# A change to a kernel

A Trainium2 kernel in Tile for eight cores. Each change is traced through the code before it is run; then its result is given, and at the end why.

## The inputs

From the reference program:

~~~python
kernel_name = 'mk_conv_preact_d4_conv_nchw256_f1c7cb'
~~~

The reference program's inputs, by name, type and shape, before any split over the cores:

~~~text
x: bfloat16 [4, 256, 56, 56]
L0_conv_reduce_w: bfloat16 [64, 256]
L0_conv_reduce_b: bfloat16 [64]
L0_conv_span_w: bfloat16 [784, 64]
L0_conv_span_b: bfloat16 [784]
L1_conv_w1: bfloat16 [256, 256, 3, 3]
L1_conv_g1: bfloat16 [256]
L1_conv_b1: bfloat16 [256]
L1_conv_rm1: bfloat16 [256]
L1_conv_rv1: bfloat16 [256]
L1_conv_w2: bfloat16 [256, 256, 3, 3]
L1_conv_g2: bfloat16 [256]
L1_conv_b2: bfloat16 [256]
L1_conv_rm2: bfloat16 [256]
L1_conv_rv2: bfloat16 [256]
L2_conv_w1: bfloat16 [64, 256]
L2_conv_bn1_gamma: bfloat16 [64]
L2_conv_bn1_beta: bfloat16 [64]
L2_conv_bn1_mean: bfloat16 [64]
L2_conv_bn1_var: bfloat16 [64]
L2_conv_w2: bfloat16 [784, 64]
L2_conv_b2: bfloat16 [784]
L2_conv_bn2_gamma: bfloat16 [256]
L2_conv_bn2_beta: bfloat16 [256]
L2_conv_bn2_mean: bfloat16 [256]
L2_conv_bn2_var: bfloat16 [256]
L3_conv_W: bfloat16 [256, 256]
L3_conv_b: bfloat16 [256]
~~~

## The kernel

This version passes the check below.

~~~python
import numpy as np
import ml_dtypes
import concourse.bass as bass
from concourse import mybir
from concourse.libnrt import PhysicalAddress, get_dma_mask_from_physical, logical_to_physical_core_id
BF = mybir.dt.bfloat16
F32 = mybir.dt.float32
ACT = mybir.ActivationFunctionType
OP = mybir.AluOpType
AX = mybir.AxisListType.X
POOL = mybir.EngineType.Pool
GROUPS = [list(range(8))]
H = W = 56
R = 28
NPX = R * W
def input_shard_spec():
    return {"x": (("core_a", "core_b"), None, None, None)}
def _tables():
    bf = ml_dtypes.bfloat16
    p = np.arange(128)
    cf = np.zeros((128, 130), np.float32)
    cf[:, 0] = (p // 16) % 2 == 0
    cf[:, 1] = (p // 16) % 2 == 1
    cf[:, 2:130] = (p[:, None] // 8 == p[None, :] // 8) / (8.0 * H * W)
    core = np.zeros((8, 128, 2), np.float32)
    for r in range(8):
        core[r, :, 0] = r % 2
        core[r, :, 1] = 1 - r % 2
    ident = np.eye(128, dtype=np.float32).astype(bf)
    k = np.arange(56)
    ang = 2 * np.pi * ((k[:, None] * k[None, :]) % 56) / 56
    cs = np.zeros((120, 112), np.float32)
    for e in range(2):
        cs[64 * e:64 * e + 56] = np.concatenate([np.cos(ang), np.sin(ang)], 1)
    cs = cs.astype(bf)
    rows = np.zeros((2, 128, 28), np.float32)
    for s in range(2):
        for e in range(2):
            y = np.concatenate([2 * np.arange(14) + e + 28 * s, 2 * np.arange(14) + e + 28 * (1 - s)])
            rows[s, 32 * e:32 * e + 28] = np.cos(ang[y, 28 * s:28 * s + 28])
            rows[s, 64 + 32 * e:64 + 32 * e + 28] = -np.sin(ang[y, 28 * s:28 * s + 28])
    return cf, core, ident, cs, rows.astype(bf)
def _phys(logical):
    return logical_to_physical_core_id(logical, 0, trn_type="TRN2")
def _route(arm, logical):
    ph = _phys(logical)
    pa = PhysicalAddress.from_phys(ph)
    return dict(pid=pa.pnc, routing_id=pa.rid, dma_engine_mask=get_dma_mask_from_physical(int(arm) % 128, ph))
def kernel(tc, ins, outs):
    nc = tc.nc
    out = outs[0]
    x = ins["x"]
    t_cf, t_core, t_id, t_cs, t_rows = _tables()
    d_cf = nc.inline_tensor(t_cf, name="tab_cf")
    d_core = nc.inline_tensor(t_core, name="tab_core")
    d_id = nc.inline_tensor(t_id, name="tab_id")
    d_cs = nc.inline_tensor(t_cs, name="tab_cs")
    d_rows = nc.inline_tensor(t_rows, name="tab_rows")
    pid = nc.sync.partition_id()
    half = pid % 2
    with (
        tc.sbuf_pool(name="keep", bufs=1) as kp,
        tc.sbuf_pool(name="tmp", bufs=3) as tp,
        tc.psum_pool(name="ps", bufs=1) as pp,
    ):
        def psum_tr():
            return pp.tile([128, 1024], BF, name="tr", tag="pb", bufs=2)
        def psum_a():
            return pp.tile([128, 2, 512], F32, name="pa", tag="pa", bufs=3)
        def psum_b():
            return pp.tile([128, 512], F32, name="pb", tag="pb", bufs=2)
        xres = kp.tile([128, 2, NPX], BF, name="xres")
        for ct in range(2):
            xc = x[0, 128 * ct:128 * ct + 128, :, :].rearrange("c h w -> c (h w)")
            nc.sync.dma_start(out=xres[:, ct, :], in_=xc[:, bass.ds(half * NPX, NPX)])
        xh0 = kp.tile([128, 2, 6 * W], BF, name="xh0")
        nc.scalar.dma_start(out=xh0[:], in_=x[0, :, 25:31, :].rearrange("(t p) h w -> p t (h w)", p=128))
        ident = kp.tile([128, 128], BF, name="ident")
        nc.scalar.dma_start(out=ident[:], in_=d_id[:, :])
        core = kp.tile([128, 2], F32, name="core")
        nc.sync.dma_start(out=core[:], in_=d_core[bass.ds(pid, 1), :, :].rearrange("o p f -> (o p) f"))
        cf = kp.tile([128, 130], F32, name="cf")
        sm, tmk = core[:, 0:1], core[:, 1:2]
        me, mo = cf[:, 0:1], cf[:, 1:2]
        warm = kp.tile([128, 1], F32, name="warm")
        nc.vector.memset(warm[:], 1.0)
        nc.scalar.activation(out=warm[:], in_=warm[:], func=ACT.Sqrt)
        def load_inv(pre, red, span, bias):
            r = kp.tile([64, 256], BF, name=pre + "_r")
            nc.scalar.dma_start(out=r[:], in_=ins[red][:, :])
            s = kp.tile([98, 8, 64], BF, name=pre + "_s")
            nc.scalar.dma_start(out=s[:], in_=ins[span][:, :].rearrange("(t p) c -> p t c", p=98))
            b = kp.tile([65, 784], BF, name=pre + "_b", tag="span_b")
            nc.scalar.dma_start(out=b[64:65, :], in_=ins[bias][:].rearrange("(o c) -> o c", o=1))
            T = kp.tile([128, 16, 136], BF, name=pre + "_T", tag="inv_T")
            nc.vector.memset(T[:], 0.0)
            rT = kp.tile([128, 2, 64], BF, name=pre + "_rT")
            return dict(r=r, s=s, b=b, T=T, rT=rT)
        def prep_inv(d):
            ps = psum_tr()
            for ct in range(2):
                nc.tensor.transpose(ps[:, 64 * ct:64 * ct + 64], d["r"][:, 128 * ct:128 * ct + 128], ident[0:64, 0:64])
            nc.vector.tensor_copy(out=d["rT"][:].rearrange("p a b -> p (a b)"), in_=ps[:, 0:128])
            ps2 = psum_tr()
            for t in range(8):
                nc.tensor.transpose(ps2[0:64, 98 * t:98 * t + 98], d["s"][:, t, :], ident[0:98, 0:98])
            Tv = d["T"][:, :, 21:21 + 98].rearrange("p g (y x) -> p g y x", x=14)
            for t in range(2):
                gs = slice(8 * t, 8 * t + 8)
                nc.vector.tensor_copy(out=Tv[0:64, gs, :, 0:7], in_=ps2[0:64, 392 * t:392 * t + 392].rearrange("p (g y x) -> p g y x", y=7, x=7))
                nc.vector.tensor_copy(out=Tv[64:65, gs, :, 0:7], in_=d["b"][64:65, 392 * t:392 * t + 392].rearrange("p (g y x) -> p g y x", y=7, x=7))
        i0 = load_inv("L0", "L0_conv_reduce_w", "L0_conv_span_w", "L0_conv_span_b")
        nc.sync.dma_start(out=cf[:], in_=d_cf[:, :])
        rb0 = kp.tile([64, 1], BF, name="rb0")
        nc.sync.dma_start(out=rb0[:], in_=ins["L0_conv_reduce_b"][:].rearrange("(c o) -> c o", o=1))
        xn = kp.tile([128, 2, 34, 62], BF, name="xn")
        for ct in range(2):
            nc.gpsimd.memset(xn[:, ct, :, 0:3], 0.0)
            nc.gpsimd.memset(xn[:, ct, :, 59:62], 0.0)
        h65 = kp.tile([128, NPX], BF, name="h65")
        nc.vector.memset(h65[64:128, :], 0.0)
        nc.vector.memset(h65[64:65, :], 1.0)
        cs = kp.tile([120, 112], BF, name="cs")
        rows = kp.tile([128, 28], BF, name="rows")
        w3T = kp.tile([128, 2, 256], BF, name="w3T")
        ones = kp.tile([128, 120], BF, name="ones")
        mimg = kp.tile([120, 32], BF, name="mimg")
        rowsx = xn[:].rearrange("p a b c -> p (a b c)")[:, 0:3584].rearrange("p (a b) -> p a b", b=128)
        mid = kp.tile([128, 4 * 8 * 784], BF, name="mid")
        wT = [mid[:, 4608 * i:4608 * i + 4608].rearrange("p (c t o) -> p c t o", c=2, t=9) for i in range(2)]
        x1n = mid[:, 9216:12928].rearrange("p (c h w) -> p c h w", c=2, w=58)
        h1 = mid[:, 12928:16408].rearrange("p (c h w) -> p c h w", c=2, w=58)
        wraw = [mid[:, 16408 + 2304 * i:16408 + 2304 * i + 2304].rearrange("p (a b) -> p a b", b=9) for i in range(2)]
        w3 = mid[:, 22584:23096].rearrange("p (a b) -> p a b", a=2)
        nc.vector.memset(mid[:, 22584:], 0.0)
        for ct in range(2):
            for t in (x1n, h1):
                nc.gpsimd.memset(t[:, ct, :, 0:1], 0.0)
                nc.gpsimd.memset(t[:, ct, :, 57:58], 0.0)
        def conv_weights(i, wr, act):
            k = 0
            for ot in range(2):
                for ct in range(2):
                    for t0, n in ((0, 8), (8, 1)):
                        ps = psum_tr()
                        for t in range(n):
                            nc.tensor.transpose(ps[:, 128 * t:128 * t + 128], wr[ot][:, 128 * ct:128 * ct + 128, t0 + t], ident[:])
                        e = nc.scalar.copy if k in act else nc.vector.tensor_copy
                        k += 1
                        e(out=wT[i][:, ct, t0:t0 + n, 128 * ot:128 * ot + 128], in_=ps[:, 0:128 * n].rearrange("p (t o) -> p t o", o=128))
        def load_conv_weights(wn, wr):
            for ot in range(2):
                (nc.scalar if ot else nc.sync).dma_start(out=wr[ot].rearrange("p a b -> p (a b)"),
                                   in_=ins[wn][128 * ot:128 * ot + 128, :, :, :].rearrange("o c h w -> o (c h w)"))
        def exchange(parts, name):
            with tc.collective(replica_groups=GROUPS, shared_outs=[p[0] for p in parts], sems=len(parts), alternate_barrier_sems=True) as cc:
                for arm in tc.SwitchCoreId([POOL], n=128):
                    to = _route(arm, arm.logical ^ 1)
                    assert bin(to["dma_engine_mask"]).count("1") == 16
                    for sem, (dst, src) in zip(cc.sems, parts):
                        cc.remote_dma(dst, src(arm.logical % 2), remote_sem=sem, **to)
                for sem, (dst, src) in zip(cc.sems, parts):
                    cc.wait_inc(sem, 16, acquire=[dst])
        def coeffs(mine, theirs):
            g = psum_b()
            nc.tensor.matmul(g[:, 0:4], cf[:, 2:130], mine, start=True, stop=False)
            nc.tensor.matmul(g[:, 0:4], cf[:, 2:130], theirs, start=False, stop=True)
            gv = g[:, 0:4].rearrange("p (a b) -> p a b", b=2)
            ab = tp.tile([128, 2, 6], F32, name="ab")
            sq = tp.tile([128, 2, 2], F32, name="sq")
            nc.scalar.activation(out=sq[:, :, 0], in_=gv[:, :, 0], func=ACT.Square)
            nc.vector.scalar_tensor_tensor(out=sq[:, :, 1], in0=gv[:, :, 1], scalar=1e-5, in1=sq[:, :, 0], op0=OP.add, op1=OP.subtract)
            nc.scalar.activation(out=sq[:, :, 1], in_=sq[:, :, 1], func=ACT.Sqrt)
            nc.vector.reciprocal(out=ab[:, :, 0], in_=sq[:, :, 1])
            nc.vector.scalar_tensor_tensor(out=ab[:, :, 1], in0=gv[:, :, 0], scalar=-1.0, in1=ab[:, :, 0], op0=OP.mult, op1=OP.mult)
            return ab
        def halo_coeffs(ab):
            nc.vector.tensor_scalar(out=ab[:, :, 2:4], in0=ab[:, :, 0:2], scalar1=sm, scalar2=None, op0=OP.mult)
            nc.vector.tensor_scalar(out=ab[:, :, 4:6], in0=ab[:, :, 0:2], scalar1=tmk, scalar2=None, op0=OP.mult)
        def affine(dst, src, ab, ct, k):
            nc.vector.tensor_scalar(out=dst, in0=src, scalar1=ab[:, ct, k:k + 1], scalar2=ab[:, ct, k + 1:k + 2], op0=OP.mult, op1=OP.add)
        def img(t, ct, r0, n):
            return t[:, ct, r0 * W:(r0 + n) * W].rearrange("p (h w) -> p h w", w=W)
        def normalize(dst, p0, ab, nh, top, bot, pieces):
            for r0, n in pieces:
                for ct in range(2):
                    affine(dst[:, ct, nh + r0:nh + r0 + n, p0:p0 + W], img(xres, ct, r0, n), ab, ct, 0)
            halo_coeffs(ab)
            for ct in range(2):
                affine(dst[:, ct, 0:nh, p0:p0 + W], top(ct), ab, ct, 2)
                affine(dst[:, ct, nh + R:, p0:p0 + W], bot(ct), ab, ct, 4)
        sums = [kp.tile([128, 2, 2], F32, name=f"sums{i}") for i in range(4)]
        theirs = [kp.tile([128, 6], F32, name=f"theirs{i}") for i in range(4)]
        def flat4(t):
            return t[:].rearrange("p a b -> p (a b)")
        for ct in range(2):
            junk = mid[:, 4608:4608 + 1568]
            nc.vector.tensor_scalar(out=junk, in0=xres[:, ct, :], scalar1=1.0, scalar2=0.0, op0=OP.mult, op1=OP.add, accum_out=sums[0][:, ct, 0:1])
            junk = mid[:, 4608 + 1568 * (ct + 1):4608 + 1568 * (ct + 2)] if ct == 0 else mid[:, 21016:21016 + 1568]
            nc.scalar.activation(out=junk, in_=xres[:, ct, :], func=ACT.Square, accum_out=sums[0][:, ct, 1:2])
        exchange([(theirs[0][:, 0:4], lambda s: flat4(sums[0]))], "x0")
        load_conv_weights("L1_conv_w1", wraw)
        prep_inv(i0)
        conv_weights(0, wraw, (0, 3, 4, 7))
        ab = coeffs(flat4(sums[0]), theirs[0][:, 0:4])
        normalize(xn, 3, ab, 3, lambda ct: img(xh0, ct, 0, 3), lambda ct: img(xh0, ct, 3, 3), ((0, R),))
        def involution(ip, d, hfun, epilogue, acc, dve):
            xT = ip.tile([124, 17, 256], BF, name="xT", tag="xT")
            k = 0
            for p0, n in ((2, 4), (6, 4), (10, 4), (14, 3), (0, 2)):
                ps = psum_tr()
                for i in range(n):
                    for ct in range(2):
                        nc.tensor.transpose(ps[0:124, 256 * i + 128 * ct:256 * i + 128 * ct + 128],
                                            xn[:, ct, 2 * (p0 + i):2 * (p0 + i) + 2, :].rearrange("p a b -> p (a b)"), ident[:])
                e = (nc.scalar.copy, nc.vector.tensor_copy)[k % 2]
                k += 1
                e(out=xT[:, p0:p0 + n, :].rearrange("p a b -> p (a b)"), in_=ps[0:124, 0:256 * n])
            Xp = ip.tile([112, 7, 14, 256], BF, name="Xp", tag="Xp")
            k = 0
            for bx in range(7):
                for yi in range(8):
                    q = (nc.sync, nc.gpsimd)[k % 2]
                    k += 1
                    s0 = (yi % 2) * 62 + 8 * bx
                    q.dma_start(out=Xp[14 * yi:14 * yi + 14, bx, :, :], in_=xT[s0:s0 + 14, yi // 2:yi // 2 + 14, :])
            for c in range(4):
                ps = psum_b()
                for ct in range(2):
                    nc.tensor.matmul(ps[0:64, 0:392], d["rT"][:, ct, :], xn[:, ct, 3 + 7 * c:10 + 7 * c, 3:59], start=(ct == 0), stop=(ct == 1))
                hfun(h65[0:64, 392 * c:392 * c + 392], ps[0:64, 0:392])
            hv = h65[:].rearrange("p (by po bx xo) -> p po xo by bx", by=14, po=2, bx=7)
            A = [ip.tile([112, 98, 128], BF, name=f"A{ct}", tag=f"A{ct}") for ct in range(2)]
            cnt = [0]
            late = []
            nc.vector.memset(acc[:], 0.0)
            def gen(g):
                for po in range(2):
                    ps = psum_a()
                    for xo in range(8):
                        w0 = 21 - (14 * po + xo)
                        nc.tensor.matmul(ps[0:112, xo // 4, 98 * (xo % 4):98 * (xo % 4) + 98], d["T"][:, g, w0:w0 + 112], hv[:, po, xo, :, :], start=True, stop=True)
                    e = nc.vector.tensor_copy if cnt[0] % 9 in dve else nc.scalar.copy
                    cnt[0] += 1
                    c0 = 16 * (g % 8) + 8 * po
                    e(out=A[g // 8][:, :, c0:c0 + 8].rearrange("p n (b q) -> p n b q", b=2), in_=ps[0:112, :, 0:392].rearrange("p b (q n) -> p n b q", q=4))
            def main(bx, ct):
                ps = psum_b()
                pv = ps[:, 0:448].rearrange("p (b c) -> p b c", c=32)
                for by in range(14):
                    for st in range(4):
                        nc.tensor.matmul(pv[32 * st:32 * st + 32, by, :], Xp[:, bx, by, 128 * ct + 32 * st:128 * ct + 32 * st + 32],
                                         A[ct][:, 7 * by + bx, 32 * st:32 * st + 32], start=True, stop=True)
                r = xres[:, ct, :].rearrange("p (h w) -> p h w", w=W)[:, :, 8 * bx:8 * bx + 8]
                epilogue(bx, ct, pv[:, :, 0:16], pv[:, :, 16:32], r)
                while late:
                    late.pop(0)()
                if bx in (1, 3, 5, 6):
                    b0 = bx - bx % 2
                    v = xres[:, ct, :].rearrange("p (h w) -> p h w", w=W)[:, :, 8 * b0:8 * bx + 8]
                    def square():
                        t3 = tp.tile([128, 28, 16], BF, name="et3")
                        nc.scalar.activation(out=t3[:, :, 0:8 * (bx - b0 + 1)], in_=v, func=ACT.Square, accum_out=acc[:, ct, 1, b0 // 2:b0 // 2 + 1])
                    late.append(square)
            for g in range(8):
                gen(g)
            for i in range(8):
                gen(8 + i)
                if i:
                    main(i - 1, 0)
            for bx in range(7):
                main(bx, 1)
            while late:
                late.pop(0)()
        def rows8(t):
            return t[:].rearrange("p b (o x) -> p (b o) x", x=8)
        with tc.sbuf_pool(name="inv", bufs=1) as ip:
            def h0(o, i):
                nc.scalar.activation(out=o, in_=i, func=ACT.Identity, bias=rb0[:, 0:1], scale=1.0)
            acc1 = kp.tile([128, 2, 2, 7], F32, name="acc1")
            def ep0(bx, ct, pe, po, r):
                t = tp.tile([128, 14, 16], F32, name="et")
                nc.scalar.activation(out=t[:], in_=pe, func=ACT.Identity, scale=me)
                t2 = tp.tile([128, 14, 16], BF, name="et2")
                nc.vector.scalar_tensor_tensor(out=t2[:], in0=po, scalar=mo, in1=t[:], op0=OP.mult, op1=OP.add, accum_out=acc1[:, ct, 0, bx:bx + 1])
                nc.vector.tensor_tensor(out=r, in0=rows8(t2), in1=r, op=OP.add)
            involution(ip, i0, h0, ep0, acc1, (1, 3, 5, 7))
            def finish_stats(i, acc, carry):
                nc.vector.tensor_reduce(out=flat4(sums[i]), in_=acc, op=OP.add, axis=AX)
                if carry is not None:
                    nc.vector.tensor_tensor(out=sums[i][:, :, 0], in0=sums[i][:, :, 0], in1=carry[:, :, 0], op=OP.add)
            halo = kp.tile([128, 2, 3 * W], BF, name="halo")
            def halo_parts(nh):
                n = nh * W
                return [(halo[:, ct, 0:n], lambda s, ct=ct: xres[:, ct, 0:n] if s else xres[:, ct, NPX - n:NPX]) for ct in range(2)]
            finish_stats(1, acc1[:].rearrange("p a b c -> p (a b) c"), sums[0])
            exchange(halo_parts(2) + [(theirs[1][:, 0:4], lambda s: flat4(sums[1]))], "x1")
            ab = coeffs(flat4(sums[1]), theirs[1][:, 0:4])
            hr = lambda ct: img(halo, ct, 0, 2)
            normalize(x1n, 1, ab, 2, hr, hr, ((0, 16), (16, 12)))
            names = ["L1_conv_g1", "L1_conv_g2", "L2_conv_bn1_gamma", "L2_conv_bn2_gamma",
                     "L1_conv_b1", "L1_conv_b2", "L2_conv_bn1_beta", "L2_conv_bn2_beta",
                     "L1_conv_rm1", "L1_conv_rm2", "L2_conv_bn1_mean", "L2_conv_bn2_mean",
                     "L1_conv_rv1", "L1_conv_rv2", "L2_conv_bn1_var", "L2_conv_bn2_var", "L3_conv_b"]
            NP_ = len(names)
            prow = kp.tile([NP_, 256], BF, name="prow")
            nc.gpsimd.memset(prow[:], 0.0)
            for i, n in enumerate(names):
                L = ins[n].shape[0]
                nc.gpsimd.dma_start(out=prow[i:i + 1, 0:L], in_=ins[n][:].rearrange("(o c) -> o c", o=1))
            par = kp.tile([128, 2, NP_], F32, name="par")
            psp = psum_tr()
            for ct in range(2):
                nc.tensor.transpose(psp[:, 32 * ct:32 * ct + NP_], prow[:, 128 * ct:128 * ct + 128], ident[0:NP_, 0:NP_])
            nc.vector.tensor_copy(out=par[:], in_=psp[:, 0:64].rearrange("p (a b) -> p a b", b=32)[:, :, 0:NP_])
            bn = kp.tile([128, 2, 2, 4], F32, name="bn")
            bt = kp.tile([128, 2, 4], F32, name="bt")
            nc.vector.tensor_scalar(out=bt[:], in0=par[:, :, 12:16], scalar1=1e-5, scalar2=None, op0=OP.add)
            nc.scalar.activation(out=bt[:], in_=bt[:], func=ACT.Sqrt)
            nc.vector.reciprocal(out=bt[:], in_=bt[:])
            nc.vector.tensor_tensor(out=bn[:, :, 0, :], in0=bt[:], in1=par[:, :, 0:4], op=OP.mult)
            nc.vector.tensor_tensor(out=bt[:], in0=par[:, :, 8:12], in1=bn[:, :, 0, :], op=OP.mult)
            nc.vector.tensor_tensor(out=bn[:, :, 1, :], in0=par[:, :, 4:8], in1=bt[:], op=OP.subtract)
            bn4e = kp.tile([128, 2, 2], F32, name="bn4e")
            nc.vector.tensor_scalar(out=bn4e[:, :, 0], in0=bn[:, :, 0, 3], scalar1=me, scalar2=None, op0=OP.mult)
            nc.vector.tensor_scalar(out=bn4e[:, :, 1], in0=bn[:, :, 0, 3], scalar1=mo, scalar2=None, op0=OP.mult)
            def scale(k, ct):
                return bn[:, ct, 0, k:k + 1]
            def shift(k, ct):
                return bn[:, ct, 1, k:k + 1]
            wr2 = ip.tile([128, 2, 256, 9], BF, name="wr2", tag="A0")
            wr2 = [wr2[:, ot, :, :] for ot in range(2)]
            load_conv_weights("L1_conv_w2", wr2)
            conv_weights(1, wr2, range(8))
            def conv(ps, src, w, r0, n, mt):
                k = 0
                for ct in range(2):
                    for ky in range(3):
                        for kx in range(3):
                            nc.tensor.matmul(ps[:, mt, 0:n * W], w[:, ct, 3 * ky + kx, 128 * mt:128 * mt + 128],
                                             src[:, ct, r0 + ky:r0 + ky + n, kx:kx + W], start=(k == 0), stop=(k == 17))
                            k += 1
                return ps[:, mt, 0:n * W].rearrange("p (h w) -> p h w", w=W)
            for r0, n in ((8, 8), (16, 7), (0, 8), (23, 7)):
                ps = psum_a()
                for mt in range(2):
                    v = conv(ps, x1n, wT[0], r0, n, mt)
                    nc.scalar.activation(out=h1[:, mt, r0:r0 + n, 1:57], in_=v, func=ACT.Relu, scale=scale(0, mt), bias=shift(0, mt))
                    if r0 == 0:
                        nc.vector.tensor_scalar(out=h1[:, mt, 0, 1:57], in0=h1[:, mt, 0, 1:57], scalar1=sm, scalar2=None, op0=OP.mult)
                    if r0 == 23:
                        nc.vector.tensor_scalar(out=h1[:, mt, 29, 1:57], in0=h1[:, mt, 29, 1:57], scalar1=tmk, scalar2=None, op0=OP.mult)
            acc2 = kp.tile([128, 2, 2, 4], F32, name="acc2")
            for i, c in enumerate((1, 0, 3, 2)):
                ps = psum_a()
                for mt in range(2):
                    v = conv(ps, h1, wT[1], 7 * c, 7, mt)
                    t = tp.tile([128, 392], BF, name="ct_")
                    nc.vector.scalar_tensor_tensor(out=t[:].rearrange("p (h w) -> p h w", w=W), in0=v, scalar=scale(1, mt),
                                                   in1=x1n[:, mt, 2 + 7 * c:9 + 7 * c, 1:57], op0=OP.mult, op1=OP.add)
                    t2 = tp.tile([128, 392], BF, name="ct2_")
                    nc.scalar.activation(out=t2[:], in_=t[:], func=ACT.Relu, bias=shift(1, mt), scale=1.0, accum_out=acc2[:, mt, 0, c:c + 1])
                    r = xres[:, mt, 392 * c:392 * c + 392]
                    nc.vector.tensor_tensor(out=r, in0=r, in1=t2[:], op=OP.add)
                    t3 = tp.tile([128, 392], BF, name="ct3_")
                    nc.scalar.activation(out=t3[:], in_=r, func=ACT.Square, accum_out=acc2[:, mt, 1, c:c + 1])
            nc.scalar.dma_start(out=cs[:], in_=d_cs[:, :])
            nc.sync.dma_start(out=rows[:], in_=d_rows[bass.ds(half, 1), :, :].rearrange("o p f -> (o p) f"))
            nc.scalar.dma_start(out=w3[:], in_=ins["L3_conv_W"][:, :].rearrange("(t p) c -> p t c", p=128))
            nc.gpsimd.memset(ones[:], 1.0)
            nc.gpsimd.memset(mimg[:, 28:32], 0.0)
            ps = psum_tr()
            for ct in range(2):
                for ot in range(2):
                    nc.tensor.transpose(ps[:, 256 * ct + 128 * ot:256 * ct + 128 * ot + 128], w3[:, ot, 128 * ct:128 * ct + 128], ident[:])
            nc.vector.tensor_copy(out=w3T[:].rearrange("p a b -> p (a b)"), in_=ps[:, 0:512])
            i2 = load_inv("L2", "L2_conv_w1", "L2_conv_w2", "L2_conv_b2")
            prep_inv(i2)
            finish_stats(2, acc2[:].rearrange("p a b c -> p (a b) c"), sums[1])
            exchange(halo_parts(3) + [(theirs[2][:, 0:4], lambda s: flat4(sums[2]))], "x2")
            ab = coeffs(flat4(sums[2]), theirs[2][:, 0:4])
            hr3 = lambda ct: img(halo, ct, 0, 3)
            normalize(xn, 3, ab, 3, hr3, hr3, ((0, R),))
            def h2(o, i):
                nc.scalar.activation(out=o, in_=i, func=ACT.Relu, scale=scale(2, 0)[0:64], bias=shift(2, 0)[0:64])
            acc3 = kp.tile([128, 2, 2, 7], F32, name="acc3")
            def ep2(bx, ct, pe, po, r):
                t = tp.tile([128, 14, 16], F32, name="et")
                nc.scalar.activation(out=t[:], in_=pe, func=ACT.Identity, scale=bn4e[:, ct, 0:1], bias=shift(3, ct))
                t2 = tp.tile([128, 14, 16], BF, name="et2")
                nc.vector.scalar_tensor_tensor(out=t2[:], in0=po, scalar=bn4e[:, ct, 1:2], in1=t[:], op0=OP.mult, op1=OP.add)
                nc.vector.scalar_tensor_tensor(out=r, in0=rows8(t2), scalar=0.0, in1=r, op0=OP.max, op1=OP.add, accum_out=acc3[:, ct, 0, bx:bx + 1])
            involution(ip, i2, h2, ep2, acc3, (1, 3, 5, 7))
            nc.gpsimd.tensor_copy(out=rowsx, in_=rows[:].unsqueeze(2).to_broadcast([128, 28, 128]))
        with tc.sbuf_pool(name="fin", bufs=1) as fp:
            mine = fp.tile([128, 6], F32, name="f_mine")
            nc.vector.tensor_reduce(out=mine[:, 0:4], in_=acc3[:].rearrange("p a b c -> p (a b) c"), op=OP.add, axis=AX)
            nc.vector.tensor_scalar(out=mine[:, 4:6], in0=xres[:, :, 0], scalar1=tmk, scalar2=None, op0=OP.mult)
            exchange([(theirs[3][:, 0:6], lambda s: mine[:, 0:6])], "x3")
            ab = coeffs(mine[:, 0:4], theirs[3][:, 0:4])
            av = fp.tile([128, 2, 2], BF, name="av")
            nc.vector.tensor_scalar(out=av[:], in0=ab[:, :, 0:2], scalar1=1.0 / 256, scalar2=None, op0=OP.mult)
            pm = psum_b()
            for ct in range(2):
                nc.tensor.matmul(pm[0:120, 16:17], ones[:], av[:, ct, 1:2], start=(ct == 0), stop=(ct == 1))
            for r in range(R):
                e, m = r % 2, 56 if r % 2 else 64
                for ct in range(2):
                    nc.tensor.matmul(pm[64 * e:64 * e + m, r // 2:r // 2 + 1], xres[:, ct, W * r:W * r + m], av[:, ct, 0:1], start=(ct == 0), stop=(ct == 1))
            mconst = fp.tile([120, 1], F32, name="mconst")
            nc.vector.tensor_copy(out=mconst[:], in_=pm[0:120, 16:17])
            nc.vector.tensor_scalar(out=mimg[:, 0:14], in0=pm[0:120, 0:14], scalar1=mconst[:, 0:1], scalar2=None, op0=OP.add)
            mrem = fp.tile([120, 14], BF, name="mrem")
            exchange([(mrem[:], lambda s: mimg[:, 0:14])], "x4")
            xg = fp.tile([128, 2, NPX], BF, name="xg")
            for ct in range(2):
                affine(xg[:, ct, :], xres[:, ct, :], ab, ct, 0)
            x00 = fp.tile([128, 2], BF, name="x00")
            t0 = fp.tile([128, 2], F32, name="x00t")
            nc.vector.tensor_tensor(out=t0[:], in0=mine[:, 4:6], in1=theirs[3][:, 4:6], op=OP.add)
            nc.vector.tensor_tensor(out=t0[:], in0=t0[:], in1=ab[:, :, 0], op=OP.mult)
            nc.vector.tensor_tensor(out=x00[:], in0=t0[:], in1=ab[:, :, 1], op=OP.add)
            cfv = fp.tile([128, 2], F32, name="cfv")
            for ot in range(2):
                ps = psum_b()
                for ct in range(2):
                    nc.tensor.matmul(ps[:, 0:1], w3T[:, ct, 128 * ot:128 * ot + 128], x00[:, ct:ct + 1], start=(ct == 0), stop=(ct == 1))
                nc.scalar.activation(out=cfv[:, ot:ot + 1], in_=ps[:, 0:1], func=ACT.Sigmoid, bias=par[:, ot, 16:17], scale=1.0)
            nc.vector.tensor_copy(out=mimg[:, 14:28], in_=mrem[:])
            pt = psum_b()
            for t in range(2):
                for e in range(2):
                    p0, p1 = 64 * e, 64 * e + 56
                    nc.tensor.matmul(pt[64 * t + 32 * e:64 * t + 32 * e + 32, 0:56], mimg[p0:p1, 0:32], cs[p0:p1, 56 * t:56 * t + 56], start=True, stop=True)
            t1 = fp.tile([128, 56], BF, name="t1")
            nc.vector.tensor_copy(out=t1[:], in_=pt[:, 0:56])
            fin = fp.tile([128, 2 * NPX], BF, name="fin")
            chunks = ((0, 5), (5, 7), (12, 8), (20, 8))
            with tc.collective(replica_groups=GROUPS, shared_outs=[mid[:]], sems=4, alternate_barrier_sems=True) as cc:
                parts = []
                for c, (r0, n) in enumerate(chunks):
                    f = n * W
                    ps = psum_a()
                    for u in range(n):
                        nc.tensor.matmul(ps[:, 0, W * u:W * u + W], rowsx[:, r0 + u, :], t1[:], start=True, stop=True)
                    mine_c = fin[:, 2 * W * r0:2 * W * (r0 + n)]
                    all_c = mid[:, 16 * W * r0:16 * W * (r0 + n)].rearrange("p (r f) -> p r f", r=8)
                    parts.append((mine_c, all_c))
                    for ct in range(2):
                        sl = slice(W * r0, W * (r0 + n))
                        t = tp.tile([128, 448], BF, name="ft_")
                        nc.scalar.activation(out=t[:, 0:f], in_=ps[:, 0, 0:f], func=ACT.Identity, bias=cfv[:, ct:ct + 1], scale=1.0)
                        t2 = tp.tile([128, 448], BF, name="ft2_")
                        nc.vector.tensor_tensor(out=t2[:, 0:f], in0=t[:, 0:f], in1=xg[:, ct, sl], op=OP.mult)
                        nc.vector.tensor_tensor(out=mine_c[:, f * ct:f * ct + f], in0=t2[:, 0:f], in1=xres[:, ct, sl], op=OP.add)
                    for arm in tc.SwitchCoreId([POOL], n=128):
                        rank = arm.logical % 8
                        if rank:
                            cc.remote_dma(all_c[:, rank, :], mine_c, remote_sem=cc.sems[c], **_route(arm, arm.logical - rank))
                        else:
                            if c == 0:
                                cc.wait_entry_barrier(synchronizes=[mid[:]])
                            k = sum(bin(_route(_phys(arm.logical + k), arm.logical)["dma_engine_mask"]).count("1") for k in range(1, 8))
                            cc.wait_inc(cc.sems[c], k, acquire=[all_c[:, 1:8, :]])
                def store(c, r, src, q):
                    r0, n = chunks[c]
                    q.dma_start(out=out[r // 2, :, R * (r % 2) + r0:R * (r % 2) + r0 + n, :].rearrange("(t p) h w -> p t (h w)", p=128),
                                in_=src.rearrange("p (t f) -> p t f", t=2))
                for c in range(4):
                    store(c, 0, parts[c][0], (nc.sync, nc.sync, nc.scalar, nc.scalar)[c])
                for c in range(4):
                    for r in range(1, 8):
                        store(c, r, parts[c][1][:, r, :], (nc.sync, nc.scalar)[r % 2])
~~~

## The check

Each version is built for the chip and then run in the instruction-level simulator with its race detector on. The run must end, and the outputs must be finite and agree with the reference within bounds. A version can fail by a data race, a semaphore race, a deadlock, NaN or inf, wrong values, a read of memory that it has not written, or a refusal by the build. The simulator fills memory that was never written with NaN and refuses most reads of bytes that still belong to an earlier tile. Tile gives a tile its slot at its first write; tiles of one tag take their slots in the order in which the code first writes them, while other ready work may be reordered; a deadlock over slots is found when the kernel is built.

## Change 1, to the kernel above

~~~diff
--- before.py
+++ after.py
@@ -73,13 +73,13 @@
         for ct in range(2):
             xc = x[0, 128 * ct:128 * ct + 128, :, :].rearrange("c h w -> c (h w)")
             nc.sync.dma_start(out=xres[:, ct, :], in_=xc[:, bass.ds(half * NPX, NPX)])
-        xh0 = kp.tile([128, 2, 6 * W], BF, name="xh0")
-        nc.scalar.dma_start(out=xh0[:], in_=x[0, :, 25:31, :].rearrange("(t p) h w -> p t (h w)", p=128))
         ident = kp.tile([128, 128], BF, name="ident")
         nc.scalar.dma_start(out=ident[:], in_=d_id[:, :])
+        cf = kp.tile([128, 130], F32, name="cf")
+        nc.scalar.dma_start(out=cf[:], in_=d_cf[:, :])
         core = kp.tile([128, 2], F32, name="core")
         nc.sync.dma_start(out=core[:], in_=d_core[bass.ds(pid, 1), :, :].rearrange("o p f -> (o p) f"))
-        cf = kp.tile([128, 130], F32, name="cf")
+        xh0 = kp.tile([128, 2, 6 * W], BF, name="xh0")
         sm, tmk = core[:, 0:1], core[:, 1:2]
         me, mo = cf[:, 0:1], cf[:, 1:2]
         warm = kp.tile([128, 1], F32, name="warm")
@@ -89,7 +89,7 @@
             r = kp.tile([64, 256], BF, name=pre + "_r")
             nc.scalar.dma_start(out=r[:], in_=ins[red][:, :])
             s = kp.tile([98, 8, 64], BF, name=pre + "_s")
-            nc.scalar.dma_start(out=s[:], in_=ins[span][:, :].rearrange("(t p) c -> p t c", p=98))
+            nc.sync.dma_start(out=s[:], in_=ins[span][:, :].rearrange("(t p) c -> p t c", p=98))
             b = kp.tile([65, 784], BF, name=pre + "_b", tag="span_b")
             nc.scalar.dma_start(out=b[64:65, :], in_=ins[bias][:].rearrange("(o c) -> o c", o=1))
             T = kp.tile([128, 16, 136], BF, name=pre + "_T", tag="inv_T")
@@ -110,7 +110,7 @@
                 nc.vector.tensor_copy(out=Tv[0:64, gs, :, 0:7], in_=ps2[0:64, 392 * t:392 * t + 392].rearrange("p (g y x) -> p g y x", y=7, x=7))
                 nc.vector.tensor_copy(out=Tv[64:65, gs, :, 0:7], in_=d["b"][64:65, 392 * t:392 * t + 392].rearrange("p (g y x) -> p g y x", y=7, x=7))
         i0 = load_inv("L0", "L0_conv_reduce_w", "L0_conv_span_w", "L0_conv_span_b")
-        nc.sync.dma_start(out=cf[:], in_=d_cf[:, :])
+        nc.sync.dma_start(out=xh0[:], in_=x[0, :, 25:31, :].rearrange("(t p) h w -> p t (h w)", p=128))
         rb0 = kp.tile([64, 1], BF, name="rb0")
         nc.sync.dma_start(out=rb0[:], in_=ins["L0_conv_reduce_b"][:].rearrange("(c o) -> c o", o=1))
         xn = kp.tile([128, 2, 34, 62], BF, name="xn")
@@ -132,26 +132,23 @@
         h1 = mid[:, 12928:16408].rearrange("p (c h w) -> p c h w", c=2, w=58)
         wraw = [mid[:, 16408 + 2304 * i:16408 + 2304 * i + 2304].rearrange("p (a b) -> p a b", b=9) for i in range(2)]
         w3 = mid[:, 22584:23096].rearrange("p (a b) -> p a b", a=2)
-        nc.vector.memset(mid[:, 22584:], 0.0)
         for ct in range(2):
             for t in (x1n, h1):
                 nc.gpsimd.memset(t[:, ct, :, 0:1], 0.0)
                 nc.gpsimd.memset(t[:, ct, :, 57:58], 0.0)
-        def conv_weights(i, wr, act):
+        def conv_weights(i, ot, wr, act):
             k = 0
-            for ot in range(2):
-                for ct in range(2):
-                    for t0, n in ((0, 8), (8, 1)):
-                        ps = psum_tr()
-                        for t in range(n):
-                            nc.tensor.transpose(ps[:, 128 * t:128 * t + 128], wr[ot][:, 128 * ct:128 * ct + 128, t0 + t], ident[:])
-                        e = nc.scalar.copy if k in act else nc.vector.tensor_copy
-                        k += 1
-                        e(out=wT[i][:, ct, t0:t0 + n, 128 * ot:128 * ot + 128], in_=ps[:, 0:128 * n].rearrange("p (t o) -> p t o", o=128))
-        def load_conv_weights(wn, wr):
-            for ot in range(2):
-                (nc.scalar if ot else nc.sync).dma_start(out=wr[ot].rearrange("p a b -> p (a b)"),
-                                   in_=ins[wn][128 * ot:128 * ot + 128, :, :, :].rearrange("o c h w -> o (c h w)"))
+            for ct in range(2):
+                for t0, n in ((0, 8), (8, 1)):
+                    ps = psum_tr()
+                    for t in range(n):
+                        nc.tensor.transpose(ps[:, 128 * t:128 * t + 128], wr[:, 128 * ct:128 * ct + 128, t0 + t], ident[:])
+                    e = nc.scalar.copy if k in act else nc.vector.tensor_copy
+                    k += 1
+                    e(out=wT[i][:, ct, t0:t0 + n, 128 * ot:128 * ot + 128], in_=ps[:, 0:128 * n].rearrange("p (t o) -> p t o", o=128))
+        def load_conv_weights(i, ot, wr, q):
+            q.dma_start(out=wr.rearrange("p a b -> p (a b)"),
+                        in_=ins[("L1_conv_w1", "L1_conv_w2")[i]][128 * ot:128 * ot + 128, :, :, :].rearrange("o c h w -> o (c h w)"))
         def exchange(parts, name):
             with tc.collective(replica_groups=GROUPS, shared_outs=[p[0] for p in parts], sems=len(parts), alternate_barrier_sems=True) as cc:
                 for arm in tc.SwitchCoreId([POOL], n=128):
@@ -196,14 +193,14 @@
         for ct in range(2):
             junk = mid[:, 4608:4608 + 1568]
             nc.vector.tensor_scalar(out=junk, in0=xres[:, ct, :], scalar1=1.0, scalar2=0.0, op0=OP.mult, op1=OP.add, accum_out=sums[0][:, ct, 0:1])
-            junk = mid[:, 4608 + 1568 * (ct + 1):4608 + 1568 * (ct + 2)] if ct == 0 else mid[:, 21016:21016 + 1568]
+            junk = mid[:, 4608 + 1568 * (ct + 1):4608 + 1568 * (ct + 2)] if ct == 0 else mid[:, 18712:18712 + 1568]
             nc.scalar.activation(out=junk, in_=xres[:, ct, :], func=ACT.Square, accum_out=sums[0][:, ct, 1:2])
         exchange([(theirs[0][:, 0:4], lambda s: flat4(sums[0]))], "x0")
-        load_conv_weights("L1_conv_w1", wraw)
+        load_conv_weights(0, 0, wraw[0], nc.sync)
         prep_inv(i0)
-        conv_weights(0, wraw, (0, 3, 4, 7))
         ab = coeffs(flat4(sums[0]), theirs[0][:, 0:4])
         normalize(xn, 3, ab, 3, lambda ct: img(xh0, ct, 0, 3), lambda ct: img(xh0, ct, 3, 3), ((0, R),))
+        conv_weights(0, 0, wraw[0], range(4))
         def involution(ip, d, hfun, epilogue, acc, dve):
             xT = ip.tile([124, 17, 256], BF, name="xT", tag="xT")
             k = 0
@@ -244,46 +241,48 @@
                     cnt[0] += 1
                     c0 = 16 * (g % 8) + 8 * po
                     e(out=A[g // 8][:, :, c0:c0 + 8].rearrange("p n (b q) -> p n b q", b=2), in_=ps[0:112, :, 0:392].rearrange("p b (q n) -> p n b q", q=4))
-            def main(bx, ct):
-                ps = psum_b()
-                pv = ps[:, 0:448].rearrange("p (b c) -> p b c", c=32)
+            def main(b0, ct):
+                nb = min(2, 7 - b0)
+                ps = psum_a()
+                h = 112 * nb
+                pv = ps[:, :, 0:2 * h].rearrange("p k (e b o u x) -> p k b e o u x", e=2, b=7, o=2, u=nb)
                 for by in range(14):
-                    for st in range(4):
-                        nc.tensor.matmul(pv[32 * st:32 * st + 32, by, :], Xp[:, bx, by, 128 * ct + 32 * st:128 * ct + 32 * st + 32],
-                                         A[ct][:, 7 * by + bx, 32 * st:32 * st + 32], start=True, stop=True)
-                r = xres[:, ct, :].rearrange("p (h w) -> p h w", w=W)[:, :, 8 * bx:8 * bx + 8]
-                epilogue(bx, ct, pv[:, :, 0:16], pv[:, :, 16:32], r)
+                    for u in range(nb):
+                        for st in range(4):
+                            nc.tensor.matmul(pv[32 * st:32 * st + 32, by // 7, by % 7, :, :, u, :], Xp[:, b0 + u, by, 128 * ct + 32 * st:128 * ct + 32 * st + 32],
+                                             A[ct][:, 7 * by + b0 + u, 32 * st:32 * st + 32].rearrange("p (e o x) -> p e o x", e=2, o=2), start=True, stop=True)
+                r = xres[:, ct, :].rearrange("p (h w) -> p h w", w=W)[:, :, 8 * b0:8 * b0 + 8 * nb]
+                epilogue(b0 // 2, ct, ps[:, :, 0:h], ps[:, :, h:2 * h], r, 2 * h)
                 while late:
                     late.pop(0)()
-                if bx in (1, 3, 5, 6):
-                    b0 = bx - bx % 2
-                    v = xres[:, ct, :].rearrange("p (h w) -> p h w", w=W)[:, :, 8 * b0:8 * bx + 8]
-                    def square():
-                        t3 = tp.tile([128, 28, 16], BF, name="et3")
-                        nc.scalar.activation(out=t3[:, :, 0:8 * (bx - b0 + 1)], in_=v, func=ACT.Square, accum_out=acc[:, ct, 1, b0 // 2:b0 // 2 + 1])
-                    late.append(square)
+                def square():
+                    t3 = tp.tile([128, 28, 16], BF, name="et3", tag="junk")
+                    nc.scalar.activation(out=t3[:, :, 0:8 * nb], in_=r, func=ACT.Square, accum_out=acc[:, ct, 1, b0 // 2:b0 // 2 + 1])
+                late.append(square)
             for g in range(8):
                 gen(g)
             for i in range(8):
                 gen(8 + i)
-                if i:
+                if i % 2:
                     main(i - 1, 0)
-            for bx in range(7):
-                main(bx, 1)
+            for i in range(4):
+                main(2 * i, 1)
             while late:
                 late.pop(0)()
-        def rows8(t):
-            return t[:].rearrange("p b (o x) -> p (b o) x", x=8)
+        def as_rows(t, f):
+            return t[:, 0:f].rearrange("p (h w) -> p h w", h=28)
+        def halves(t, f):
+            return t[:, 0:f].rearrange("p (k f) -> p k f", k=2)
         with tc.sbuf_pool(name="inv", bufs=1) as ip:
             def h0(o, i):
                 nc.scalar.activation(out=o, in_=i, func=ACT.Identity, bias=rb0[:, 0:1], scale=1.0)
-            acc1 = kp.tile([128, 2, 2, 7], F32, name="acc1")
-            def ep0(bx, ct, pe, po, r):
-                t = tp.tile([128, 14, 16], F32, name="et")
-                nc.scalar.activation(out=t[:], in_=pe, func=ACT.Identity, scale=me)
-                t2 = tp.tile([128, 14, 16], BF, name="et2")
-                nc.vector.scalar_tensor_tensor(out=t2[:], in0=po, scalar=mo, in1=t[:], op0=OP.mult, op1=OP.add, accum_out=acc1[:, ct, 0, bx:bx + 1])
-                nc.vector.tensor_tensor(out=r, in0=rows8(t2), in1=r, op=OP.add)
+            acc1 = kp.tile([128, 2, 2, 4], F32, name="acc1")
+            def ep0(k, ct, pe, po, r, f):
+                t = tp.tile([128, 448], F32, name="et")
+                nc.scalar.activation(out=halves(t, f), in_=pe, func=ACT.Identity, scale=me)
+                t2 = tp.tile([128, 448], BF, name="et2", tag="b1")
+                nc.vector.scalar_tensor_tensor(out=halves(t2, f), in0=po, scalar=mo, in1=halves(t, f), op0=OP.mult, op1=OP.add, accum_out=acc1[:, ct, 0, k:k + 1])
+                nc.vector.tensor_tensor(out=r, in0=as_rows(t2, f), in1=r, op=OP.add)
             involution(ip, i0, h0, ep0, acc1, (1, 3, 5, 7))
             def finish_stats(i, acc, carry):
                 nc.vector.tensor_reduce(out=flat4(sums[i]), in_=acc, op=OP.add, axis=AX)
@@ -293,9 +292,12 @@
             def halo_parts(nh):
                 n = nh * W
                 return [(halo[:, ct, 0:n], lambda s, ct=ct: xres[:, ct, 0:n] if s else xres[:, ct, NPX - n:NPX]) for ct in range(2)]
+            wr2 = ip.tile([128, 3, 256, 9], BF, name="wr2", tag="A0")
+            load_conv_weights(0, 1, wr2[:, 0, :, :], nc.sync)
             finish_stats(1, acc1[:].rearrange("p a b c -> p (a b) c"), sums[0])
             exchange(halo_parts(2) + [(theirs[1][:, 0:4], lambda s: flat4(sums[1]))], "x1")
             ab = coeffs(flat4(sums[1]), theirs[1][:, 0:4])
+            conv_weights(0, 1, wr2[:, 0, :, :], range(4))
             hr = lambda ct: img(halo, ct, 0, 2)
             normalize(x1n, 1, ab, 2, hr, hr, ((0, 16), (16, 12)))
             names = ["L1_conv_g1", "L1_conv_g2", "L2_conv_bn1_gamma", "L2_conv_bn2_gamma",
@@ -305,9 +307,10 @@
             NP_ = len(names)
             prow = kp.tile([NP_, 256], BF, name="prow")
             nc.gpsimd.memset(prow[:], 0.0)
+            nc.gpsimd.memset(mid[:, 20280:], 0.0)
             for i, n in enumerate(names):
                 L = ins[n].shape[0]
-                nc.gpsimd.dma_start(out=prow[i:i + 1, 0:L], in_=ins[n][:].rearrange("(o c) -> o c", o=1))
+                nc.sync.dma_start(out=prow[i:i + 1, 0:L], in_=ins[n][:].rearrange("(o c) -> o c", o=1))
             par = kp.tile([128, 2, NP_], F32, name="par")
             psp = psum_tr()
             for ct in range(2):
@@ -328,10 +331,9 @@
                 return bn[:, ct, 0, k:k + 1]
             def shift(k, ct):
                 return bn[:, ct, 1, k:k + 1]
-            wr2 = ip.tile([128, 2, 256, 9], BF, name="wr2", tag="A0")
-            wr2 = [wr2[:, ot, :, :] for ot in range(2)]
-            load_conv_weights("L1_conv_w2", wr2)
-            conv_weights(1, wr2, range(8))
+            for k, (i, ot) in enumerate(((1, 0), (1, 1))):
+                load_conv_weights(i, ot, wr2[:, k + 1, :, :], nc.scalar)
+                conv_weights(i, ot, wr2[:, k + 1, :, :], (0, 3))
             def conv(ps, src, w, r0, n, mt):
                 k = 0
                 for ct in range(2):
@@ -355,15 +357,15 @@
                 ps = psum_a()
                 for mt in range(2):
                     v = conv(ps, h1, wT[1], 7 * c, 7, mt)
-                    t = tp.tile([128, 392], BF, name="ct_")
-                    nc.vector.scalar_tensor_tensor(out=t[:].rearrange("p (h w) -> p h w", w=W), in0=v, scalar=scale(1, mt),
+                    t = tp.tile([128, 448], BF, name="ct_", tag="b1")[:, 0:392]
+                    nc.vector.scalar_tensor_tensor(out=t.rearrange("p (h w) -> p h w", w=W), in0=v, scalar=scale(1, mt),
                                                    in1=x1n[:, mt, 2 + 7 * c:9 + 7 * c, 1:57], op0=OP.mult, op1=OP.add)
-                    t2 = tp.tile([128, 392], BF, name="ct2_")
-                    nc.scalar.activation(out=t2[:], in_=t[:], func=ACT.Relu, bias=shift(1, mt), scale=1.0, accum_out=acc2[:, mt, 0, c:c + 1])
+                    t2 = tp.tile([128, 448], BF, name="ct2_", tag="b2")[:, 0:392]
+                    nc.scalar.activation(out=t2, in_=t, func=ACT.Relu, bias=shift(1, mt), scale=1.0, accum_out=acc2[:, mt, 0, c:c + 1])
                     r = xres[:, mt, 392 * c:392 * c + 392]
-                    nc.vector.tensor_tensor(out=r, in0=r, in1=t2[:], op=OP.add)
-                    t3 = tp.tile([128, 392], BF, name="ct3_")
-                    nc.scalar.activation(out=t3[:], in_=r, func=ACT.Square, accum_out=acc2[:, mt, 1, c:c + 1])
+                    nc.vector.tensor_tensor(out=r, in0=r, in1=t2, op=OP.add)
+                    t3 = tp.tile([128, 448], BF, name="ct3_", tag="junk")[:, 0:392]
+                    nc.scalar.activation(out=t3, in_=r, func=ACT.Square, accum_out=acc2[:, mt, 1, c:c + 1])
             nc.scalar.dma_start(out=cs[:], in_=d_cs[:, :])
             nc.sync.dma_start(out=rows[:], in_=d_rows[bass.ds(half, 1), :, :].rearrange("o p f -> (o p) f"))
             nc.scalar.dma_start(out=w3[:], in_=ins["L3_conv_W"][:, :].rearrange("(t p) c -> p t c", p=128))
@@ -383,13 +385,13 @@
             normalize(xn, 3, ab, 3, hr3, hr3, ((0, R),))
             def h2(o, i):
                 nc.scalar.activation(out=o, in_=i, func=ACT.Relu, scale=scale(2, 0)[0:64], bias=shift(2, 0)[0:64])
-            acc3 = kp.tile([128, 2, 2, 7], F32, name="acc3")
-            def ep2(bx, ct, pe, po, r):
-                t = tp.tile([128, 14, 16], F32, name="et")
-                nc.scalar.activation(out=t[:], in_=pe, func=ACT.Identity, scale=bn4e[:, ct, 0:1], bias=shift(3, ct))
-                t2 = tp.tile([128, 14, 16], BF, name="et2")
-                nc.vector.scalar_tensor_tensor(out=t2[:], in0=po, scalar=bn4e[:, ct, 1:2], in1=t[:], op0=OP.mult, op1=OP.add)
-                nc.vector.scalar_tensor_tensor(out=r, in0=rows8(t2), scalar=0.0, in1=r, op0=OP.max, op1=OP.add, accum_out=acc3[:, ct, 0, bx:bx + 1])
+            acc3 = kp.tile([128, 2, 2, 4], F32, name="acc3")
+            def ep2(k, ct, pe, po, r, f):
+                t = tp.tile([128, 448], F32, name="et")
+                nc.scalar.activation(out=halves(t, f), in_=pe, func=ACT.Identity, scale=bn4e[:, ct, 0:1], bias=shift(3, ct))
+                t2 = tp.tile([128, 448], BF, name="et2", tag="b1")
+                nc.vector.scalar_tensor_tensor(out=halves(t2, f), in0=po, scalar=bn4e[:, ct, 1:2], in1=halves(t, f), op0=OP.mult, op1=OP.add)
+                nc.vector.scalar_tensor_tensor(out=r, in0=as_rows(t2, f), scalar=0.0, in1=r, op0=OP.max, op1=OP.add, accum_out=acc3[:, ct, 0, k:k + 1])
             involution(ip, i2, h2, ep2, acc3, (1, 3, 5, 7))
             nc.gpsimd.tensor_copy(out=rowsx, in_=rows[:].unsqueeze(2).to_broadcast([128, 28, 128]))
         with tc.sbuf_pool(name="fin", bufs=1) as fp:
@@ -448,9 +450,9 @@
                     parts.append((mine_c, all_c))
                     for ct in range(2):
                         sl = slice(W * r0, W * (r0 + n))
-                        t = tp.tile([128, 448], BF, name="ft_")
+                        t = tp.tile([128, 448], BF, name="ft_", tag="b1")
                         nc.scalar.activation(out=t[:, 0:f], in_=ps[:, 0, 0:f], func=ACT.Identity, bias=cfv[:, ct:ct + 1], scale=1.0)
-                        t2 = tp.tile([128, 448], BF, name="ft2_")
+                        t2 = tp.tile([128, 448], BF, name="ft2_", tag="b2")
                         nc.vector.tensor_tensor(out=t2[:, 0:f], in0=t[:, 0:f], in1=xg[:, ct, sl], op=OP.mult)
                         nc.vector.tensor_tensor(out=mine_c[:, f * ct:f * ct + f], in0=t2[:, 0:f], in1=xres[:, ct, sl], op=OP.add)
                     for arm in tc.SwitchCoreId([POOL], n=128):
~~~

### Trace

1. The diff in order.
- `cf` loads earlier on scalar. `xh0` loads later on sync. The span weights move to sync.
- `mid`: the vector memset of `22584:` goes. The second ScalarE junk moves from 21016 to 18712. A GpSimd memset of `mid[:, 20280:]` appears after exchange "x1".
- `conv_weights` and `load_conv_weights` take one `ot`. The first half is staged in `wraw[0]`, and the other three in `wr2[128,3,256,9]`, tag A0.
- `main` handles two column blocks through `psum_a` instead of `psum_b`, with 7-dim views.
- The epilogues use `halves` and `as_rows`. `acc1` and `acc3` shrink to 4 entries.
- Scratch tiles share tags b1, b2 and junk. The `prow` DMAs move to sync.

2. Early loads. `cf` is written by `nc.scalar.dma_start(out=cf[:], in_=d_cf[:, :])` before `coeffs` and the masks read it. The `xh0` tile is created first and written right after `load_inv("L0", ...)`. Its first reader is `normalize(xn, ...)`, much later in the code. Changing a queue only changes the issuer. Both are plain copies, legal on SP or ACT.

3. Is every column of `mid` still written before the final collective shares `mid[:]`? `mid` has 4*8*784 = 25088 columns.
- wT[0] is 0:4608 and wT[1] is 4608:9216.
- x1n is 9216:12928 (2*32*58 = 3712), and h1 is 12928:16408 (2*30*58 = 3480).
- wraw[0] is 16408:18712, filled by DMA.
- The ct=1 ScalarE junk is 18712:20280, since 18712 + 1568 = 20280.
- The memset covers 20280:25088, including the old junk area 21016:22584.

There is no gap. The ct=1 junk lies in wraw[1], which nothing loads or reads any more, and it does not touch wraw[0]. `w3` (22584:23096) is loaded after the memset in code order, an overlap on one tile that dependency tracking orders, so `w3` is not zeroed afterward. Closed.

4. Are all four weight blocks present?
- Call (0,0) fills wT[0] with o = 0:128 from `wraw[0]`.
- Call (0,1) fills o = 128:256 from `wr2[:,0]`.
- Calls (1,0) and (1,1) fill wT[1] from `wr2[:,1]` and `wr2[:,2]`.

The new argument is already the `[p,256,9]` slice, so `wr[:, 128*ct:128*ct+128, t0+t]` is a 128x128 view with step 9. Taps are t0=0 with n=8, then t0=8 with n=1, making nine. Each `psum_tr` use is 1024 bf16 columns at most, one 2 KiB bank. The two conv passes come after all four calls.

5. Tag A0, bufs=1. The A0 tile takes 98*128*2 = 25088 bytes per partition. `wr2` takes 3*256*9*2 = 13824, so the slot does not grow. The write order is A0 of involution one, `wr2`, then A0 of involution two. The first write of `wr2` needs only the finish of `main(...,0)` matmuls, all written earlier in the code. The last `wr2` reads are the transposes of call (1,1), long before involution two's first `gen`. Could the sync DMA block something that `main` needs? The Xp DMAs precede it and `main` needs no later sync DMA, so no cycle forms. The first write of `wr2` now sits on sync and two later ones on scalar. These are accesses to one tile, whose slot hand-over Tile orders.

6. `main`, first trip: b0=0, nb=2, h=112*2=224, 2h=448, at most 512 fp32 per bank. The split e,b,o,u,x is 2*7*2*2*8 = 448. For by=0, u=0 the output is bank 0, with e step 224, o step 16, x step 1. Middle trip: by=7 gives k=1, b=0, the second bank. Last trip: b0=6, nb=1, h=112, 2*7*2*1*8 = 224, Xp index 6, A column 7*13+6 = 97, the last of 98. Every matmul stays in one bank.

7. Do the 32 columns of A mean (e, o, x)? `c0 = 16 * (g % 8) + 8 * po` plus xo gives group parity, po, xo. That is e, o, x, as the new rearrange of the moving operand says. Its free dims are [2,2,8], matching the output's [2,2,8], which with partitions makes four dims, the operand's 4-D layout in the Trainium skill's SBUF page. Each start=True clears the has_written bits of its bank and quadrants. The PSUM page says that bits, not data, are cleared, and no matmul here accumulates, so earlier columns stay.

8. Epilogue. `ps[:, :, 0:h]` is e=0 over (b,o,u,x) for both k; `h:2h` is e=1. `halves(t, f)` with f=2h is [128,2,h], the same shape. `as_rows` cuts f into 28 rows: index k*14 + b*2 + o = 2*by + o, width u*8+x. That equals `r`, rows 0..27 and columns 8*b0 onward. The b0=6 trip gives f=224, width 8. VectorE takes one PSUM input only (`po`); `t` is SBUF. ScalarE reads `pe` in the same banks; Tile serialises two engines on a bank of one tensor.

9. Statistics. Index k = b0//2 runs 0..3, so size 4 fits. `square` captures `r`, `nb`, `b0` of its own call, and is queued after the residual update that it reads. The trailing `while late` flushes the last. `acc` is zeroed inside `involution`, and each slot sums 28*8*nb values, fully covering 56 columns by 2+2+2+1 blocks.

10. PSUM and scheduling. `pa` is 3*2 = 6 banks and `pb` 2, unchanged at 8. `main` and `gen` alternate on `pa`, and each tile's readers follow at once. `i % 2` gives i=1,3,5,7 and main(0),(2),(4),(6) for ct=0, which need only A[0], filled by the first eight gens. ct=1 comes after all sixteen.

11. Scratch tags. b1 holds et2, ct_, ft_; b2 holds ct2_, ft2_; junk holds et3, ct3_. All are 896 bytes with three buffers. Each is read soon after its write, before a fourth sibling, with no reader depending on a later tile. Sliced 392-column uses read only what they wrote. Scratch shrinks overall: et grows by 896 bytes per buffer, while eight separate tags become three.

12. `prow`: the memset precedes the sync DMAs in code and overlaps them, so it is ordered. GpSimd memsets touch SBUF only.

13. Forecast. No fault found. The riskiest access is the two-bank strided output of `main`; it closes on `h = 112 * nb` with the row order that `as_rows` rebuilds. Next is full coverage of `mid`, closed by `nc.gpsimd.memset(mid[:, 20280:], 0.0)`. A pass is expected.

Verdict before the run: it passes the check (chance of passing: 87 in 100).

### Result

The version passed the check.

## Why change 1 passed

A near version read memory that it had not written, or went out of bounds:

~~~text
concourse.bass_interp.WorkerFailure: Worker process crashed during simulation: 2 (exit code 1), 3 (exit code 1), 4 (exit code 1), 5 (exit code 1), 6 (exit code 1), 7 (exit code 1), 8 (exit code 1)
Worker 2 raised RuntimeError: Attempt to read data for sbuf tensor mid_143 (id: 25) accessed memory that's uninitialized
(The other workers' errors are in this exception's `raised`, and on stderr.)
~~~

From that version to this one:

~~~diff
--- before.py
+++ after.py
@@ -133,5 +133,4 @@
         wraw = [mid[:, 16408 + 2304 * i:16408 + 2304 * i + 2304].rearrange("p (a b) -> p a b", b=9) for i in range(2)]
         w3 = mid[:, 22584:23096].rearrange("p (a b) -> p a b", a=2)
-        nc.vector.memset(mid[:, 22584:], 0.0)
         for ct in range(2):
             for t in (x1n, h1):
@@ -195,5 +194,5 @@
             junk = mid[:, 4608:4608 + 1568]
             nc.vector.tensor_scalar(out=junk, in0=xres[:, ct, :], scalar1=1.0, scalar2=0.0, op0=OP.mult, op1=OP.add, accum_out=sums[0][:, ct, 0:1])
-            junk = mid[:, 4608 + 1568 * (ct + 1):4608 + 1568 * (ct + 2)] if ct == 0 else mid[:, 21016:21016 + 1568]
+            junk = mid[:, 4608 + 1568 * (ct + 1):4608 + 1568 * (ct + 2)] if ct == 0 else mid[:, 18712:18712 + 1568]
             nc.scalar.activation(out=junk, in_=xres[:, ct, :], func=ACT.Square, accum_out=sums[0][:, ct, 1:2])
         exchange([(theirs[0][:, 0:4], lambda s: flat4(sums[0]))], "x0")
@@ -309,4 +308,5 @@
             prow = kp.tile([NP_, 256], BF, name="prow")
             nc.gpsimd.memset(prow[:], 0.0)
+            nc.gpsimd.memset(mid[:, 20280:], 0.0)
             for i, n in enumerate(names):
                 L = ins[n].shape[0]
~~~

The place most likely to break was the coverage of `mid`. The final loop `store(c, r, parts[c][1][:, r, :], ...)` stands outside every core arm, so all eight cores read slots 1 to 7 of each chunk. The pushes go to `arm.logical - rank`, which is rank 0, so the other seven cores read whatever earlier code left in their own `mid`.

The changed weight staging no longer fills `wraw[1]`, columns 18712:21016. In the near version the second junk stayed at 21016:22584 and the vector memset began at 22584, so 18712:21016 had no writer. The last chunk starts at 17920 with slots of 896 columns. Its slots 1 to 3 cover 18816:21504, so they read 18816:21016 unwritten. The message fits: `mid_143` is uninitialized, and workers 2 to 8 crash while worker 1, likely rank 0, does not. The message does not name the reading instruction.

Here `mid[:, 18712:18712 + 1568]` writes 18712:20280, and `nc.gpsimd.memset(mid[:, 20280:], 0.0)` writes 20280:25088, which leaves no gap. The deciding rule comes from the message: a store that reads never-written SBUF fails. In the kernel before the change, loading `wraw[1]` covered the range.

On a chip. No chip run of this version is shown, and a pass in the simulator leaves that open.

The trace in hindsight. The forecast was right. Step 3 decided it: it recounts to a full cover of 0:25088, though it never names the readers, the stores of slots 1 to 7 that run on every core.

Step 11 is false in "eight separate tags become three": seven separate tags (et2, et3, ct_, ct2_, ct3_, ft_, ft2_) become three. Scratch still shrinks: per buffer 5488 bytes become 2688, against 896 added for `et`. The same step says that each scratch tile is read soon after its write; the `junk` tiles (et3, ct3_) are never read, only their `accum_out` is used, so only the order of their writes matters. Step 7 counts the partitions as one of the layout's four dims; on the SBUF page the step and count pairs serve only the later dims, and the three free dims here fit either way.

The pass settles, for the simulator, the doubts on the two-bank output in steps 6 to 8, the `wr2` slot hand-over in step 5 and the shared scratch tags in step 11.

To carry over. When a change stops loading part of a reused scratch buffer, list every column that a later read covers on each core, including cores that receive no remote data, and find its remaining writer.
